# A change to a kernel

A Trainium2 kernel in raw Bass. Each change is traced through the code before it is run; then its result is given, and at the end why.

## The inputs

From the reference program:

~~~python
kernel_name = 'mk_decoder_postln_d1_seqx_r8_bb0b5a'
~~~

The reference program's inputs, by name, type and shape:

~~~text
x: float32 [16, 128, 128]
ctx_1024: float32 [16, 128, 128]
L0_attn_Wq: float32 [128, 128]
L0_attn_bq: float32 [128]
L0_attn_Wk: float32 [128, 128]
L0_attn_bk: float32 [128]
L0_attn_Wv: float32 [128, 128]
L0_attn_bv: float32 [128]
L0_attn_Wo: float32 [128, 128]
L0_attn_bo: float32 [128]
L0_attn_Weq: float32 [128, 128]
L0_attn_beq: float32 [128]
L0_attn_Wek: float32 [128, 128]
L0_attn_bek: float32 [128]
L0_attn_amp_w: float32 [16, 128]
L0_attn_amp_b: float32 [16]
L0_attn_ph_w: float32 [16, 128]
L0_attn_ph_b: float32 [16]
L0_attn_mix_w: float32 [16, 8, 8]
L0_attn_mix_b: float32 [16, 8]
L0_attn_ln_g: float32 [128]
L0_attn_ln_b: float32 [128]
L0_xattn_Wq: float32 [128, 128]
L0_xattn_bq: float32 [128]
L0_xattn_Wk: float32 [128, 128]
L0_xattn_bk: float32 [128]
L0_xattn_Wv: float32 [128, 128]
L0_xattn_bv: float32 [128]
L0_xattn_Wo: float32 [128, 128]
L0_xattn_bo: float32 [128]
L0_ffn_gate_w: float32 [16, 128]
L0_ffn_w1: float32 [16, 128, 64]
L0_ffn_w3: float32 [16, 128, 64]
L0_ffn_w2: float32 [16, 64, 128]
~~~

## The kernel

This version passes the check below. Parts that the changes do not touch are left out, as marked.

~~~python
import math
from contextlib import ExitStack
import concourse.bass as bass
from concourse import mybir
F32 = mybir.dt.float32
BF16 = mybir.dt.bfloat16
U8 = mybir.dt.uint8
ACT = mybir.ActivationFunctionType
ALU = mybir.AluOpType
AX = mybir.AxisListType
NB = 16
S = 128
D = 128
H = 16
HD = D // H
# ... lines 16 to 19 left out
SCALE = 1.0 / math.sqrt(HD)
ENT = 0.5
DECAY = 0.1
SUP = 0.3
GH = 4
NG = H // GH
NM = NG // 2
Q_PART = (0, 1, 2, 0, 1, 0)
# ... lines 28 to 33 stand in the diff
WQ, WEQ, WK, WEK, WV, WO, XQ, XK, XV, XO = range(10)
VSZ = 2 * D + 2 * H
class Batch:
    def __init__(self, pair, par):
        self.pair, self.par = pair, par
        self.n = pair * 2 + par
    def back(self, lag):
        p = self.par - lag
        return Batch(self.pair + p // 2, p % 2)
# ... lines 43 to 45 left out
class Batch2(Batch):
    def __init__(self, quad, k):
        super().__init__(quad * 2 + k // 2, k % 2)
        self.quad, self.buf = quad, k
    def back(self, lag):
        k = self.buf - lag
        return Batch2(self.quad + k // 4, k % 4)
def slot_batch(n):
    return Batch2(n // 4, n % 4)
def head(g, j):
    return 2 * GH * (g // 2) + 2 * j + g % 2
def unit_back(b, g, lag):
    q = g - lag
    return b.back(-(q // NG)), q % NG
def build(nc, a, k, out):
    with ExitStack() as ctx:
        def sb(name, shape, dt=F32):
            return ctx.enter_context(nc.sbuf_tensor(name, shape, dt))
        def sem(name):
            return ctx.enter_context(nc.semaphore(name))
        ident = sb("ident", [128, 128])
        neg_ident = sb("neg_ident", [128, 128], BF16)
        ident_bf = sb("ident_bf", [128, 128], BF16)
        decay = sb("decay", [128, S])
        head_mask = sb("head_mask", [128, H])
# ... lines 71 to 75 left out
        mix_bd_n = sb("mix_bd_n", [128, H, HD])
        mix_bd = sb("mix_bd", [128, D])
        bv_cols = sb("bv_cols", [128, 128])
        wqk1 = sb("wqk1", [128, 2, 2, HD, H])
# ... lines 80 to 94 left out
        x_t = sb("x_t", [128, NB * S])
        c_t = sb("c_t", [128, NB * S])
# ... lines 97 to 100 left out
        ph_t = sb("ph_t", [128, 6, NB, H])
        coef = sb("coef", [128, 2, NB, H])
# ... lines 103 to 109 left out
        pf = sb("pf", [128, 2, 2, S])
        rest = sb("rest", [128, 2, 2, S])
        parts = [sb(f"parts{p}", [128, 2, 3, 2, S], BF16) for p in range(2)]
        stk = [sb(f"stk{p}", [128, 2, H, 2, S], BF16) for p in range(2)]
        stk2 = [stk[k % 2][:].rearrange("p a h u t -> p a (h u t)")[:, :, k // 2 * H * S:k // 2 * H * S + H * S]
                .rearrange("p a (h t) -> p a h t", t=S) for k in range(4)]
        scr1 = nc.dram_tensor("parts1_dram", (NB, 2, NP, 128, 2, S), BF16, kind="Internal").ap()
        scr2 = nc.dram_tensor("parts2_dram", (NB, 2, NP, 128, S), BF16, kind="Internal").ap()
        by_part = [parts[p][:].rearrange("p a c u t -> p (a c) u t") for p in range(2)]
        HIGH, MIDDLE, LOWEST = slice(0, 6, 5), slice(1, 5, 3), slice(2, 4)
        vmix = [sb(f"vmix{p}", [128, H // 2, 3, 2 * HD]) for p in range(2)]
        mixa = sb("mixa", [128, D])
        mixb = sb("mixb", [128, D])
        mixc = sb("mixc", [128, D])
# ... lines 124 to 130 stand in the diff
        rden = sb("rden", [128, H])
        attn_o = sb("attn_o", [128, D])
        attn_ot = sb("attn_ot", [128, D])
        res = sb("res", [128, D])
        res1 = [sb(f"res1{p}", [128, D]) for p in range(2)]
        res2 = [sb(f"res2{p}", [128, D]) for p in range(2)]
# ... lines 137 to 140 left out
        zero_col = sb("zero_col", [128, 1])
# ... lines 142 to 149 left out
        shares_t = sb("shares_t", [128, 2, S])
        shares_dram = nc.dram_tensor("shares_dram", (2, NE, NB // 2 * S), F32, kind="Internal").ap()
        scratch = stk[0][:].rearrange("p a h u t -> p (a h u t)").bitcast(F32)
# ... lines 153 to 155 left out
        share = [stk[1][:].rearrange("p a h u t -> p (a h u t)").bitcast(F32)[:, TC * kk:TC * kk + TC] for kk in range(KC)]
# ... lines 157 to 164 left out
        bank = [ctx.enter_context(nc.psum_tensor(f"bank{i}", [128, 512], F32)) for i in range(8)]
# ... lines 166 to 183 left out
        class Layer:
            def __init__(self, n, kinds):
                self.kinds = kinds
                self.stack_step = 16 * 2
                self.spill_step = 16 * 5
                self.proj_done = sem(f"proj_done{n}")
                self.proj_ev = sem(f"proj_ev{n}")
                self.ent_ev = sem(f"ent_ev{n}")
                self.high = sem(f"high{n}")
                self.rest = sem(f"rest{n}")
# ... lines 194 to 200 stand in the diff
                self.maxed = sem(f"maxed{n}")
                self.top_t = sem(f"top_t{n}")
                self.top_t_ev = sem(f"top_t_ev{n}")
                self.shifted = sem(f"shifted{n}")
                self.exped = sem(f"exped{n}")
                self.turned = sem(f"turned{n}")
# ... lines 207 to 212 left out
                self.normed = sem(f"normed{n}")
                self.norm_step = sem(f"norm_step{n}")
                self.o_t = sem(f"o_t{n}")
                self.o_t_ev = sem(f"o_t_ev{n}")
                self.o_out = sem(f"o_out{n}")
                self.tail = sem(f"tail{n}")
# ... lines 219 to 225 stand in the diff
        centre = sem("centre")
        gain = sem("gain")
        summed = sem("summed")
        sum_stats = sem("sum_stats")
        sum_mv = sem("sum_mv")
        turn1 = sem("turn1")
# ... lines 232 to 255 left out
        FT = 10
# ... lines 257 to 268 left out
        def _(sp):
            sp.dma_start(ident[:], k["ident"]).then_inc(in_const, 16)
            def load_x(c, done):
                sp.dma_start(x_tok[:, 4 * c:4 * c + 4, :],
# ... lines 273 to 275 left out
            for i, n in enumerate(names):
                sp.dma_start(wn[:, i, :], a[n]).then_inc(in_qk if i < 4 else in_w, 16)
# ... lines 278 to 281 left out
            for c in range(4):
                sp.dma_start(c_tok[:, 4 * c:4 * c + 4, :],
                             a["ctx_1024"][4 * c:4 * c + 4].rearrange("b t d -> t b d")).then_inc(in_c, 16)
            def load_ffn():
                sp.dma_start(w1[:].rearrange("p (e i) -> p e i", e=NE),
                             a["L0_ffn_w1"].rearrange("e h i -> h e i")).then_inc(in_ffn, 16)
                sp.dma_start(w3[:].rearrange("p (e i) -> p e i", e=NE),
                             a["L0_ffn_w3"].rearrange("e h i -> h e i")).then_inc(in_ffn, 16)
                sp.dma_start(w2[:], a["L0_ffn_w2"].rearrange("(c e) i h -> (e i) c h", e=2)).then_inc(in_ffn, 16)
            def spill(L, b):
                sp.wait_ge(L.low, b.n + 1)
                if L is L1:
                    src = by_part[b.par].rearrange("p k u t -> p k (u t)")
                    dst = scr1[bass.ds(b.n, 1)].rearrange("b a s p u t -> p (b a) s (u t)")
                else:
                    src = by_part[b.par][:, :, 0, :]
                    dst = scr2[bass.ds(b.n, 1)].rearrange("b a s p t -> p (b a) s t")
                for side in range(2):
                    sp.dma_start(dst[:, side, 0:3], src[:, 3 * side:3 * side + 3]).then_inc(L.spilled[b.par], 16)
                    sp.dma_start(dst[:, side, 3:5], src[:, 4 * side:4 * side + 2]).then_inc(L.spilled[b.par], 16)
                sp.dma_start(dst[:, :, 5], src[:, HIGH]).then_inc(L.spilled[b.par], 16)
            def stack1(b, half):
                if half == 0:
                    sp.wait_ge(L1.spilled[b.par], b.pair * L1.spill_step + L1.spill_step)
                if not isinstance(b.n, int) or b.n >= 2:
                    sp.wait_ge(L1.scores, NG * b.n - NG - NM + NM * half)
                src = scr1[bass.ds(b.n, 1)].rearrange("b a s (f h) u t -> a (b s f) h (u t)", h=H)
                dst = stk[b.par][:].rearrange("p a h u t -> p a h (u t)")
                at = H // 2 * half
# ... lines 311 to 325 stand in the diff
                    if b.back(-1).live:
                        spill(L1, b.back(-1))
                    if isinstance(p, int) and p == 0:
# ... lines 329 to 334 stand in the diff
            with sp.Fori(1, NB // 2 - 1) as p:
                pair1(p)
            pair1(NB // 2 - 1)
# ... lines 338 to 346 stand in the diff
                quad2(q)
            quad2(3)
            def spill_shares(half):
                sp.wait_ge(route_ev, half + 1)
                sp.dma_start(shares_dram[half].rearrange("e (b t) -> (e b) t", t=S), shares_t[:, half, :]
                             ).then_inc(shares_out, 16)
                sp.wait_ge(shares_out, half * 16 + 16)
            def load_share(c, kk):
                if c >= 1:
                    sp.wait_ge(weighted, (c - 1) * KC + kk + 1)
                at = TC * (c % 2)
                for e in range(2):
                    sp.dma_start(share[kk][INTER * e:INTER * e + INTER, :],
                                 shares_dram[c // 2, 2 * kk + e, at:at + TC].unsqueeze(0).broadcast_to([INTER, TC])
                                 ).then_inc(shared[kk], 16)
            def store(c):
                sp.wait_ge(ftail, c * FT + FT)
                sp.dma_start(out[c * 4:c * 4 + 4].rearrange("b t d -> t b d"), fout[:]).then_inc(stored, 16)
            spill_shares(0)
            sp.wait_ge(L2.shifted, NG * NB)
# ... lines 367 to 374 left out
            sp.wait_ge(stored, 16 * NCH)
        @block.gpsimd
        def _(pool):
            def rows(dst, src):
                n = src.shape[0]
                pool.dma_start(dst, src.unsqueeze(0).broadcast_to([128, n])).then_inc(in_rows, 16)
            for r, n in enumerate(("L0_attn_bq", "L0_attn_beq", "L0_attn_bk", "L0_attn_bek", "L0_xattn_bq",
                                   "L0_xattn_bk", "L0_attn_bv")):
                pool.dma_start(bias_rows[r:r + 1, :], a[n].unsqueeze(0)).then_inc(in_bias, 16)
            rows(row_in[:, 0:D], a["L0_attn_bv"])
            rows(row_in[:, D:2 * D], a["L0_attn_mix_b"].rearrange("h o -> (h o)"))
            rows(row_in[:, 2 * D:2 * D + H], a["L0_attn_amp_b"])
            rows(row_in[:, 2 * D + H:VSZ], a["L0_attn_ph_b"])
# ... lines 388 to 392 left out
            pool.memset(stk[1][:].rearrange("p a h u t -> p (a h u t)").bitcast(F32), 0.0).then_inc(zeroed[1], 1)
            pool.memset(minus_half[:], -0.5)
            pool.memset(eps_col[:], EPS)
            pool.memset(zero_col[:], 0.0)
# ... lines 397 to 410 left out
            def mix_values(b):
                if isinstance(b.n, int) and b.n == 0:
                    pool.wait_ge(gate_step, 12)
                if not isinstance(b.n, int) or b.n >= 2:
                    pool.wait_ge(L1.pv, NM * b.n - NM)
                row = vsz[:, bass.ds(b.n, 1), :].rearrange("p b n -> p (b n)")
                val = row[:, 0:D]
                sup = row[:, D:2 * D].rearrange("p (h f) -> p h f", f=HD)
                c1 = coef[:, 0, bass.ds(b.n, 1), :].rearrange("p b h -> p (b h)").unsqueeze(2)
                c2 = coef[:, 1, bass.ds(b.n, 1), :].rearrange("p b h -> p (b h)").unsqueeze(2)
                ma = mixa[:].rearrange("p (h f) -> p h f", f=HD)
                mb = mixb[:].rearrange("p (h f) -> p h f", f=HD)
                pool.tensor_tensor(ma, sup, c1.broadcast_to([128, H, HD]), ALU.mult).then_inc(L1.v_step, 1)
                pool.tensor_tensor(mb[:, :, 1:HD], sup[:, :, 0:HD - 1], c2.broadcast_to([128, H, HD - 1]),
# ... lines 425 to 427 left out
                pool.tensor_tensor(mixc[:], mixa[:], mixb[:], ALU.add).then_inc(L1.v_step, 1)
                pool.wait_ge(L1.v_step, b.n * 4 + 4)
                pool.tensor_tensor(vmix[b.par][:, :, 0:3:2, 0:HD],
                                   mixc[:].rearrange("p (a e f) -> p a e f", e=2, f=HD),
                                   val.rearrange("p (a e f) -> p a e f", e=2, f=HD), ALU.add).then_inc(L1.v_ready, 1)
            def inverse_root(b, which):
# ... lines 434 to 439 left out
                c = slice(which, which + 1)
                pool.tensor_tensor(veps[:, c], mv[:, which, 1:2], eps_col[:, 0:1], ALU.add
                                   ).then_inc(root_step[which], 1)
                pool.tensor_tensor(neg_mean[:, c], zero_col[:, 0:1], mv[:, which, 0:1], ALU.subtract
# ... lines 444 to 448 left out
            def gain_and_sum(b):
# ... lines 450 to 454 left out
                pool.tensor_tensor(res2[b.par][:], gained[:], xl_all[:, bass.ds(b.n, 1), :].rearrange("p b n -> p (b n)"),
                                   ALU.add).then_inc(summed, 1)
# ... lines 457 to 484 left out
            pool.tensor_tensor(xb_all[:], x_tok[:], bo1[:].unsqueeze(1).broadcast_to([128, NB, D]),
                               ALU.add).then_inc(pool_set, 1)
            pool.tensor_tensor(xl_all[:], x_tok[:], ln_b[:].unsqueeze(1).broadcast_to([128, NB, D]),
                               ALU.add).then_inc(pool_set, 1)
# ... lines 489 to 495 left out
            def residual_bias(lo, hi):
                pool.wait_ge(x1_out, hi)
                pool.tensor_tensor(xb_all[:, lo:hi, :], x1[:, lo:hi, :],
                                   bo2[:].unsqueeze(1).broadcast_to([128, hi - lo, D]), ALU.add).then_inc(xb2, 1)
            def values2(b):
                if isinstance(b.n, int) and b.n < 2:
                    pool.wait_ge(L1.pv, NM * NB)
                    pool.wait_ge(v2_ready, 4)
                else:
                    pool.wait_ge(L2.pv, NM * b.n - NM)
                pool.tensor_copy(vmix[b.par][:, :, 0:3:2, 0:HD],
                                 v2_all[:, bass.ds(b.n, 1), :].rearrange("p b (a e f) -> p (b a) e f", e=2, f=HD)
                                 ).then_inc(L2.v_ready, 1)
            def slot2(b):
                if b.back(5).live:
                    power(L2, b.back(5), 0, 4, 1, TAIL2)
                if b.back(-3).live:
                    remainder(L2, b.back(-3))
                if b.back(1).live:
                    values2(b.back(1))
                if b.back(-3).live:
                    lowest(L2, b.back(-3))
# ... lines 518 to 566 left out
        def _(pe):
            def project1(b, side):
                if side == 0 and (not isinstance(b.n, int) or b.n >= 1):
                    pe.wait_ge(L1.proj_ev, b.n * 2)
                    pe.wait_ge(L1.ent_ev, b.n * 2)
                xt = x_t[:, bass.ds(b.n * S, S)]
                for ent in range(2):
                    m = pe.matmul(bank[6][:, 256 * side + 128 * ent:256 * side + 128 * ent + 128],
                                  wqk1[:, side, ent, :, :].rearrange("p f h -> p (f h)"), xt, start=True, stop=True)
                if side == 1:
                    m.then_inc(L1.proj_done, 1)
            def project2(b):
                if not isinstance(b.n, int) or b.n >= 1:
                    pe.wait_ge(L2.proj_ev, b.n * 2)
                    if not isinstance(b.n, int) or b.n >= 5:
                        pe.wait_ge(L2.top_t_ev, b.n - 4)
                pe.matmul(bank[6][:, 0:128], xw_t[:, 0, :], x_t[:, bass.ds(b.n * S, S)], start=True, stop=True)
                pe.matmul(bank[6][:, 128:256], xw_t[:, 1, :], c_t[:, bass.ds(b.n * S, S)],
# ... lines 585 to 590 stand in the diff
                    pe.wait_ge(L1.picked, u - 1)
                for j in range(GH):
                    m = pe.matmul(bank[E_BANK[g % 2]][:, 128 * j:128 * j + 128], stk[b.par][:, 0, head(g, j), 1, :],
                                  stk[b.par][:, 1, head(g, j), 1, :], start=True, stop=True)
                m.then_inc(L1.ent_scores, 1)
            def score(b, g):
                u = b.n * NG + g
                if not isinstance(u, int) or u >= 2:
                    pe.wait_ge(L1.exped, u - 1)
                for j in range(GH):
                    m = pe.matmul(bank[g % 2][:, 128 * j:128 * j + 128], stk[b.par][:, 0, head(g, j), 0, :],
                                  stk[b.par][:, 1, head(g, j), 0, :], start=(j == 0), stop=True,
                                  skip_group_check=True)
                m.then_inc(L1.scores, 1)
            def subtract_max(b, g):
                u = b.n * NG + g
                pe.wait_ge(L1.maxed, u + 1)
                pe.matmul(bank[g % 2][:].rearrange("p (h t) -> p h t", h=GH), neg_ident[:],
                          shift[:, g % 2, :].unsqueeze(2).broadcast_to([128, GH, S]),
                          start=False, stop=True, skip_group_check=True).then_inc(L1.shifted, 1)
            def turn(b, g):
                u = b.n * NG + g
                pe.wait_ge(L1.exped, u + 1)
                if not isinstance(u, int) or u >= 1:
                    pe.wait_ge(L1.turned_ev, u)
                for j in range(GH):
                    t = pe.transpose(bank[3][:, 128 * j:128 * j + 128], prob[g % 2][:, j, :], ident[:])
# ... lines 618 to 625 stand in the diff
                    m = pe.matmul(bank[S2_BANK[g % 2]][:, 128 * j:128 * j + 128], stk2[b.buf][:, 0, head(g, j), :],
                                  stk2[b.buf][:, 1, head(g, j), :], start=True, stop=True)
# ... lines 628 to 635 stand in the diff
                    pe.wait_ge(L2.top_t_ev, b.n)
                pe.transpose(bank[6][0:H, 256:256 + S // 2].bitcast(BF16), top[:, b.par, :], ident_bf[:]
                             ).then_inc(L2.top_t, 1)
            def score_t(b, g):
# ... lines 640 to 656 stand in the diff
                pe.wait_ge(done, b.n * NG + 2 * m + 2)
                if m == 0:
                    pe.wait_ge(L.v_ready, b.n + 1)
                    if not isinstance(b.n, int) or b.n >= 1:
                        pe.wait_ge(L.pv_ev, b.n)
                    elif L is L2:
                        pe.wait_ge(L1.pv_ev, NB)
                for j in range(GH):
                    for e in range(2):
                        w = pe.matmul(bank[4][32 * j:32 * j + 32, 128 * m:128 * m + 128],
                                      vmix[b.par][:, head(2 * m, j) // 2, e:e + 2, :].rearrange("p e f -> p (e f)"),
                                      prob_t[2 * m + e][:, j, :], start=(e == 0), stop=(e == 1),
                                      skip_group_check=True)
                w.then_inc(L.pv, 1)
            def to_tokens(L, b, steps):
# ... lines 672 to 676 left out
                for m in range(NM):
# ... lines 678 to 689 left out
            def unit1(bb, g):
# ... lines 691 to 707 left out
                for lag, stage in ((1, subtract_max), (2, turn)):
                    ub, ug = unit_back(b, g, lag)
                    if ub.live:
                        stage(ub, ug)
                if g == 1 and b3.live:
                    to_tokens(L1, b3, TAIL1)
            def slot1(p, par):
                for g in range(NG):
                    unit1(Batch(p, par), g)
            def pair1(p):
# ... lines 718 to 740 stand in the diff
                for g in range(NG):
                    unit2(bb, g)
            pe.wait_ge(in_const, 16)
            pe.wait_ge(in_qk, 4 * 16)
            for i, w in enumerate((WQ, WEQ, WK, WEK)):
# ... lines 746 to 808 left out
            def begin2(n, g):
                if (n, g) == (13, 0):
                    pe.wait_ge(L1.proj_ev, 2 * NB)
# ... lines 812 to 819 left out
                if n in (14, 15, 16) and g == 0:
                    pe.wait_ge(v2_ready, n - 13)
                    project2(Batch2(0, n - 14))
                if n in (14, 15, 16) and g == 2:
                    pe.wait_ge(L2.proj_ev, 2 * n - 26)
# ... lines 825 to 835 left out
            def turn_shares(half, to):
                pe.wait_ge(route, (half + 1) * RT_STEPS)
                pe.transpose(bank[to][:, 0:128], shares[:, half, :, :].rearrange("p e b -> p (e b)"), ident[:]
# ... lines 839 to 859 left out
                for g in range(NG):
                    unit1(Batch(n // 2, n % 2), g)
                    begin2(n, g)
            for n in range(NB + 1, NB + 3):
                for g in range(NG):
# ... lines 865 to 870 stand in the diff
                    if (n, g) == (NB + 1, 2):
                        turn_x1(1)
                if n == NB + 1:
                    pe.wait_ge(turn1_ev, 2)
            out_product(L1, Batch(NB // 2 - 1, 1), wo_t[:])
# ... lines 876 to 885 left out
            pe.wait_ge(L2.exped, NG * NB)
            pe.wait_ge(in_ffn, 3 * 16)
            def up(c, kk):
                u = c * KC + kk
                late = not isinstance(u, int) or u >= 2
                xt = x_t[:, bass.ds(c * TC, TC)]
# ... lines 892 to 899 left out
            def down_product(c, kk):
# ... lines 901 to 904 left out
                for t in range(4):
                    m = pe.matmul(bank[4 + c % 2][:, 128 * t:128 * t + 128], actt[u % 3][:, 128 * t:128 * t + 128],
                                  w2[:, kk, :], start=(kk == 0 and t == 0), stop=(kk == KC - 1),
                                  skip_group_check=True)
# ... lines 909 to 938 left out
        def _(act):
# ... lines 940 to 944 left out
            def take_projection(L, b, decayed):
# ... lines 946 to 949 left out
                at = 256 if decayed else 128
                act.activation(pf[:, 0, 0, :], bank[6][:, 0:128], ACT.Identity, bias=bias_q[:, layer:layer + 1],
                               scale=SCALE).then_inc(L.proj_ev, 1)
                col = 2 if decayed else 5
                act.activation(pf[:, 1, 0, :], bank[6][:, at:at + 128], ACT.Identity,
                               bias=bias_t[:, col:col + 1]).then_inc(L.proj_ev, 1)
                if decayed:
                    act.activation(pf[:, 0, 1, :], bank[6][:, 128:256], ACT.Identity, bias=bias_q[:, 2:3],
                                   scale=SCALE * ENT).then_inc(L.ent_ev, 1)
                    act.activation(pf[:, 1, 1, :], bank[6][:, 384:512], ACT.Identity,
                                   bias=bias_t[:, 3:4]).then_inc(L.ent_ev, 1)
            def high(L, b, decayed):
                act.wait_ge(L.proj_ev, b.n * 2 + 2)
                if decayed:
                    act.wait_ge(L.ent_ev, b.n * 2 + 2)
                if not isinstance(b.n, int) or b.n >= 2:
                    act.wait_ge(L.spilled[b.par], b.pair * L.spill_step)
                act.copy(by_part[b.par][:, HIGH, L.kinds, :], pf[:, :, L.kinds, :]).then_inc(L.high, 1)
            def middle(L, b):
                act.wait_ge(L.rest, b.n + 1)
                act.copy(by_part[b.par][:, MIDDLE, L.kinds, :], rest[:, :, L.kinds, :]).then_inc(L.mid, 1)
            def exponent(L, b, g):
                u = b.n * NG + g
                act.wait_ge(L.shifted, u + 1)
                if not isinstance(u, int) or u >= 2:
                    act.wait_ge(L.turned, u - 1)
                act.activation(prob[g % 2][:].rearrange("p h t -> p (h t)"), bank[g % 2][:], ACT.Exp
                               ).then_inc(L.exped, 1)
            def exponent2(b, g):
                u = b.n * NG + g
                act.wait_ge(L2.shifted, u + 1)
                if not isinstance(u, int) or u >= 4:
                    act.wait_ge(L2.pv, b.n * NM + g // 2 - 1)
                else:
                    act.wait_ge(L1.pv, NM * NB)
                act.activation(prob_t[g][:].rearrange("p h t -> p (h t)"), bank[2 + g % 2][:], ACT.Exp
# ... lines 986 to 996 stand in the diff
                if not isinstance(u, int) or u >= 4:
                    act.wait_ge(L.pv, b.n * NM + g // 2 - 1)
                act.copy(prob_t[g][:].rearrange("p h t -> p (h t)"), bank[3][:]).then_inc(L.turned_ev, 1)
            def take_pv(L, b):
                act.wait_ge(L.pv, b.n * NM + NM)
# ... lines 1002 to 1005 left out
                act.copy(pvs[:].rearrange("p m t -> p (m t)"), bank[4][:, 0:256]).then_inc(L.pv_ev, 1)
            def take_out(L, b):
# ... lines 1008 to 1012 left out
                act.copy(attn_ot[:], bank[7][:, 0:128]).then_inc(L.o_t_ev, 1)
            def centre_rows(b):
# ... lines 1015 to 1017 left out
                act.activation(centred[:], res1[b.par][:], ACT.Identity, bias=neg_bias[:, 0:1], scale=rstd[:, 0:1]
                               ).then_inc(centre, 1)
            def norm_x1(b):
                act.wait_ge(root[1], b.n + 1)
                act.activation(x1[:, bass.ds(b.n, 1), :].rearrange("p b n -> p (b n)"), res2[b.par][:], ACT.Identity,
                               bias=neg_bias[:, 1:2], scale=rstd[:, 1:2]).then_inc(x1_out, 1)
            def unit1(bb, g):
# ... lines 1025 to 1029 left out
                for lag, stage in ((1, exponent), (2, take_turned)):
                    ub, ug = unit_back(b, g, lag)
# ... lines 1032 to 1041 left out
                if g == 2 and bb.back(4).live:
                    centre_rows(bb.back(4))
            def slot1(p, par):
                for g in range(NG):
                    unit1(Batch(p, par), g)
            def pair1(p):
# ... lines 1048 to 1064 stand in the diff
                if g == 3 and bb.back(-3).live:
                    middle(L2, bb.back(-3))
            def slot2(bb):
                for g in range(NG):
                    unit2(bb, g)
            def take_x(c):
                act.wait_ge(pe_set, PE_X[c])
                act.copy(x_t[:, 512 * c:512 * c + 512], bank[X_BANK[c]][:]).then_inc(act_set, 1)
            def take_c(c):
                act.wait_ge(pe_set, PE_C + c + 1)
                act.copy(c_t[:, 512 * c:512 * c + 512], bank[C_BANK[c]][:]).then_inc(act_set, 1)
# ... lines 1076 to 1086 left out
            act.activation(ph_t[:, 0], vsz[:, :, 2 * D:2 * D + H], ACT.Tanh, scale=0.5).then_inc(gate_step, 1)
            act.activation(ph_t[:, 1], vsz[:, :, 2 * D + H:VSZ], ACT.Tanh).then_inc(gate_step, 1)
            act.wait_ge(gate_step, 2)
            act.activation(ph_t[:, 3], ph_t[:, 1], ACT.Abs, scale=math.pi / 2).then_inc(gate_step, 1)
            act.activation(ph_t[:, 2], ph_t[:, 1], ACT.Sin, scale=math.pi / 2).then_inc(gate_step, 1)
            act.wait_ge(gate_step, 4)
            act.activation(ph_t[:, 4], ph_t[:, 3], ACT.Sin, scale=-1.0, bias=half_pi[:, 0:1]).then_inc(gate_step, 1)
# ... lines 1094 to 1096 left out
            def take_chunk(c, frm, made, done):
                act.wait_ge(made, c + 1)
                act.copy(x_t[:, 512 * c:512 * c + 512], bank[frm][:]).then_inc(done, 1)
            def begin2(n, g):
                if (n, g) == (13, 2):
                    take_chunk(0, 6, turn1, turn1_ev)
                if (n, g) == (14, 0):
                    act.wait_ge(L1.rest, NB)
                    for p in range(2):
                        act.wait_ge(L1.spilled[p], NB // 2 * L1.spill_step)
# ... lines 1107 to 1114 left out
            def take_shares(half, frm):
                act.wait_ge(route_t, half + 1)
                act.copy(shares_t[:, half, :], bank[frm][:, 0:128]).then_inc(route_ev, 1)
# ... lines 1118 to 1174 left out
        def _(dve):
            made = [0]
            def step(ins):
                made[0] += 1
                ins.then_inc(dve_set, 1)
                return made[0]
            def after(n):
                dve.wait_ge(dve_set, n)
            def carry(n=0):
# ... lines 1184 to 1190 stand in the diff
            assert n == DV_BIAS
            dve.wait_ge(pe_set, PE_QK)
            for i in range(4):
                n = step(dve.tensor_copy(wqk1[:, i // 2, i % 2, :, :],
                                         bank[0][:, 128 * i:128 * i + 128].rearrange("p (h f) -> p f h", f=HD)))
            assert n == DV_QK
# ... lines 1197 to 1205 left out
            n = step(dve.tensor_tensor(mix_bd_n[:], mix_n[:].unsqueeze(1).broadcast_to([128, H, HD]),
                                       head_mask[:].unsqueeze(2).broadcast_to([128, H, HD]), ALU.mult))
# ... lines 1208 to 1212 left out
            step(dve.tensor_scalar(neg_ident[:], ident[:], -1.0, None, ALU.mult))
# ... lines 1214 to 1217 left out
            for i in range(2):
                step(dve.tensor_copy(xw_t[:, i, :].rearrange("p (f h) -> p f h", h=H),
# ... lines 1220 to 1232 left out
            n = step(dve.tensor_tensor(row_bias[:, D:2 * D], bank[0][:, 128:256], row_in[:, D:2 * D], ALU.add))
            assert n == DV_WALL
            after(n)
            for b in range(NB):
                dve.wait_ge(pe_set, PE_VSZ + b + 1)
                n = step(dve.tensor_tensor(vsz[:, b, :], bank[b % 4][:, 0:VSZ], row_bias[:], ALU.add))
            assert n == DV_END
            def mixing_factors():
                dve.wait_ge(gate_step, 5)
                dve.tensor_scalar(ph_t[:, 5], ph_t[:, 0], SUP / 2, SUP / 2, ALU.mult, ALU.add).then_inc(gate_step, 1)
# ... lines 1243 to 1245 left out
                dve.tensor_scalar(ph_t[:, 3], ph_t[:, 3], -2.0, 1.0, ALU.mult, ALU.add).then_inc(gate_step, 1)
# ... lines 1247 to 1251 left out
            def pick(L, b, g):
# ... lines 1253 to 1257 left out
                dve.tensor_tensor(decayed_e[:, g % 2], bank[E_BANK[g % 2]][:].rearrange("p (h t) -> p h t", h=GH),
                                  decay[:].unsqueeze(1).broadcast_to([128, GH, S]), ALU.mult).then_inc(L.picked, 1)
            def maximum(b, g):
# ... lines 1261 to 1263 left out
                if not isinstance(u, int) or u >= 2:
                    dve.wait_ge(L1.shifted, u - 1)
                carry(3)
                with nc.allow_low_precision(reason="the shift cancels"):
                    for j in range(GH):
                        m = dve.tensor_tensor_reduce(
                            out=bank[g % 2][:, 128 * j:128 * j + 128], in0=bank[g % 2][:, 128 * j:128 * j + 128],
                            in1=decayed_e[:, g % 2, j, :], scale=1.0, scalar=-3.0e38, op0=ALU.add, op1=ALU.max,
                            accum_out=shift[:, g % 2, j:j + 1])
                m.then_inc(L1.maxed, 1)
            def maximum2(b, g):
                dve.wait_ge(L2.scores, b.n * NG + g + 1)
                if g == 0 and (not isinstance(b.n, int) or b.n >= 2):
                    dve.wait_ge(L2.top_t, b.n - 1)
                with nc.allow_low_precision(reason="the shift cancels"):
                    dve.tensor_reduce(top[:, b.par, GH * g:GH * g + GH],
                                      bank[S2_BANK[g % 2]][:].rearrange("p (h t) -> p h t", h=GH),
                                      AX.X, ALU.max).then_inc(L2.maxed, 1)
            def divide(L, b):
# ... lines 1283 to 1290 left out
                dve.tensor_tensor(attn_o[:].rearrange("p (h f) -> p h f", f=HD), o[:, :, 0:HD],
                                  rden[:].unsqueeze(2).broadcast_to([128, H, HD]), ALU.mult).then_inc(L.normed, 1)
            def moments(L, b, which, src, steps, first):
                dve.wait_ge(L.tail, b.n * steps + first)
                dve.bn_stats(stats[:, which, :], src).then_inc(L.tail, 1)
# ... lines 1296 to 1299 left out
                dve.tensor_scalar(veps[:, which:which + 1], mv[:, which, 1:2], EPS, None, ALU.add
                                  ).then_inc(L.tail, 1)
            def residual(L, b, steps):
# ... lines 1303 to 1305 left out
                dve.tensor_tensor(res[:], bank[7][:, 128:256],
                                  xb_all[:, bass.ds(b.n, 1), :].rearrange("p b n -> p (b n)"),
                                  ALU.add).then_inc(L.tail, 1)
            def norm_out(L, b, which, src, dst, steps, need):
                dve.wait_ge(L.rstd, need)
                dve.tensor_scalar(dst[:, bass.ds(b.n, 1), :].rearrange("p b n -> p (b n)"), src,
# ... lines 1312 to 1322 left out
            def add_residual(b):
# ... lines 1324 to 1326 left out
                dve.tensor_tensor(res1[b.par][:], bank[7][:, 128:256],
                                  xb_all[:, bass.ds(b.n, 1), :].rearrange("p b n -> p (b n)"),
                                  ALU.add).then_inc(L1.tail, 1)
# ... lines 1330 to 1339 left out
            def normalise(b):
# ... lines 1341 to 1344 left out
                dve.tensor_tensor(attn_o[:].rearrange("p (h f) -> p h f", f=HD), o[:, :, 0:HD],
                                  rden[:].unsqueeze(2).broadcast_to([128, H, HD]), ALU.mult).then_inc(L1.normed, 1)
# ... lines 1347 to 1371 left out
                    unit1(p, par, g)
            def pair1(p):
                for par in range(2):
                    slot1(p, par)
            def unit2(bb, g):
# ... lines 1377 to 1385 stand in the diff
                    c = bb.back(5)
                    norm_out(L2, c, 0, res[:], x2, TAIL2, c.n + 1)
                if g == 3 and bb.back(4).live:
                    moments(L2, bb.back(4), 0, res[:], TAIL2, 1)
                if n in (15, 16) and NG * (n - 15) + g < 7:
# ... lines 1391 to 1394 left out
            def values(c):
                dve.wait_ge(v2_mm, c + 1)
                dve.tensor_tensor(v2_all[:, 4 * c:4 * c + 4, :],
                                  bank[6][:].rearrange("p (b n) -> p b n", b=4),
                                  bv2[:].unsqueeze(1).broadcast_to([128, 4, D]), ALU.add).then_inc(v2_ready, 1)
# ... lines 1400 to 1423 left out
            def route_stage(n, lo, hi, at):
                def by_expert(t):
                    return t.unsqueeze(2).broadcast_to([128, hi - lo, NE])
                r = [rt[:, i, lo:hi, :] for i in range(8)]
                q = [rsm[:, i, lo:hi] for i in range(4)]
                if n == 0:
                    lg = bank[at][:, 0:(hi - lo) * NE].rearrange("p (b e) -> p b e", e=NE)
# ... lines 1431 to 1433 left out
                elif n == 1:
# ... lines 1435 to 1438 left out
                    fourth = r8[:, lo:hi, TOPK - 1:TOPK].broadcast_to([128, hi - lo, NE])
                    rstep(dve.tensor_tensor(r[2], r[1], fourth, ALU.is_gt))
                    rstep(dve.tensor_tensor(r[3], r[1], fourth, ALU.is_equal))
                elif n == 2:
                    rstep(dve.tensor_reduce(q[1], r[2], AX.X, ALU.add))
                    rstep(dve.tensor_scalar(q[2], q[1], -1.0, float(TOPK), ALU.mult, ALU.add))
# ... lines 1445 to 1451 left out
                elif n == 5:
                    rstep(dve.tensor_tensor(r[6], r[6], r[3], ALU.mult))
                    rstep(dve.tensor_tensor(r[6], r[6], r[2], ALU.add))
                    rstep(dve.tensor_tensor(r[6], r[6], r[1], ALU.mult))
                else:
                    rstep(dve.tensor_reduce(q[3], r[6], AX.X, ALU.add))
# ... lines 1458 to 1460 left out
            def scan(r, src, sh, dst):
                rstep(dve.tensor_copy(r[dst][:, :, 0:sh], r[src][:, :, 0:sh]))
                rstep(dve.tensor_tensor(r[dst][:, :, sh:NE], r[src][:, :, sh:NE], r[src][:, :, 0:NE - sh], ALU.add))
# ... lines 1464 to 1482 left out
            def finish(c, part):
                at = c * FT
                if part == 0:
                    dve.wait_ge(down, c * KC + KC)
                    dve.tensor_tensor(fres[:], bank[4 + c % 2][:].rearrange("p (b n) -> p b n", b=4),
                                      x2[:, bass.ds(c * 4, 4), :], ALU.add).then_inc(ftail, 1)
                    dve.wait_ge(ftail, at + 1)
# ... lines 1490 to 1495 left out
                    dve.wait_ge(ftail, at + 5)
                    dve.tensor_scalar(fveps[:], fmv[:, :, 1], EPS, None, ALU.add).then_inc(ftail, 1)
# ... lines 1498 to 1523 left out
_OUTS = [((NB, S, D), "float32")]
def kernel(**inputs):
    import numpy as _np
    import concourse.bacc as _bacc
    from concourse import mybir as _mybir
    from concourse.bass_utils import run_bass_kernel_spmd as _run
    pos = _np.arange(S, dtype=_np.float64)
    p = _np.arange(128)
    consts = {
# ... lines 1533 to 1538 stand in the diff
    for name in inputs:
        v = _np.ascontiguousarray(inputs[name])
        arrays[f"in_{name}_dram"] = v
        args[name] = nc.dram_tensor(f"in_{name}_dram", v.shape, _mybir.dt.from_np(v.dtype), kind="ExternalInput").ap()
    for name, v in consts.items():
        v = _np.ascontiguousarray(v.astype(_np.float32))
# ... lines 1545 to 1547 left out
    for i, (shape, dtype) in enumerate(_OUTS):
        outs.append(nc.dram_tensor(f"out_{i}_dram", shape, _mybir.dt.from_np(_np.dtype(dtype)), kind="ExternalOutput").ap())
# ... lines 1550 to 1552 left out
~~~

## The check

Each version is built for the chip and then run in the instruction-level simulator with its race detector on. The run must end, and the outputs must be finite and agree with the reference within bounds. A version can fail by a data race, a semaphore race, a deadlock, NaN or inf, wrong values, a read of memory that it has not written, or a refusal by the build. The simulator fills memory that was never written with NaN and refuses most reads of bytes that still belong to an earlier tile.

## Change 1, to the kernel above

~~~diff
--- before.py
+++ after.py
@@ -28,6 +28,7 @@
 K_PART = (2, 1, 0, 1, 0, 0)
 NP = len(Q_PART)
 R = NP * HD
+MAX_ROWS = slice(64, 64 + H)
 KC = NE * INTER // 128
 TC = 512
 NCH = NB * S // TC
@@ -124,7 +125,7 @@
         decayed_e = sb("decayed_e", [128, 2, GH, S])
         shift = sb("shift", [128, 2, GH], BF16)
         top = sb("top", [128, 2, H], BF16)
-        top_t = sb("top_t", [128, 2, S], BF16)
+        top_t = sb("top_t", [H, 2, S], BF16)
         prob = [sb(f"prob{p}", [128, GH, S]) for p in range(2)]
         prob_t = [sb(f"prob_t{g}", [128, GH, S]) for g in range(NG)]
         pvs = sb("pvs", [128, NM, S])
@@ -194,7 +195,7 @@
                 self.mid = sem(f"mid{n}")
                 self.low = sem(f"low{n}")
                 self.spilled = [sem(f"spilled{n}{p}") for p in range(2)]
-                self.stacked = [sem(f"stacked{n}{p}") for p in range(4)]
+                self.stacked = [sem(f"stacked{n}{p}") for p in range(4 * n)]
                 self.ent_scores = sem(f"ent_scores{n}")
                 self.scores = sem(f"scores{n}")
                 self.picked = sem(f"picked{n}")
@@ -219,7 +220,10 @@
                 self.var_eps = sem(f"var_eps{n}")
                 self.rstd = sem(f"rstd{n}")
         L1, L2 = Layer(1, slice(0, 2)), Layer(2, slice(0, 1))
-        zeroed = [sem("zeroed0"), sem("zeroed1"), sem("zeroed2")]
+        zeroed = [sem("zeroed0"), sem("zeroed1")]
+        ones_in = sem("ones_in")
+        cleared = sem("cleared")
+        max_row = [sem("max_row0"), sem("max_row1")]
         TAIL1, TAIL2 = 3, 5
         root = [sem("root0"), sem("root1")]
         root_step = [sem("root_step0"), sem("root_step1")]
@@ -311,15 +315,21 @@
                 for side in range(2):
                     sp.dma_start(dst[0:R, side, at:at + H // 2], src[side, :, at:at + H // 2]
                                  ).then_inc(L1.stacked[2 * b.par + half], 16)
-            def stack2(b):
-                sp.wait_ge(L2.spilled[b.par], b.pair * L2.spill_step + L2.spill_step)
+            def stack2(b, half):
+                if half == 0:
+                    sp.wait_ge(L2.spilled[b.par], b.pair * L2.spill_step + L2.spill_step)
                 if not isinstance(b.n, int) or b.n >= 4:
-                    sp.wait_ge(L2.shifted, NG * b.n - 3 * NG)
+                    sp.wait_ge(L2.shifted, NG * b.n - 4 * NG + NM + NM * half)
                 else:
                     sp.wait_ge(L1.scores, NG * NB - (NG if b.n == 0 else 0))
-                src = scr2[bass.ds(b.n, 1)].rearrange("b a s (f h) t -> a (b s f) h t", h=H)
-                for side in range(2):
-                    sp.dma_start(stk2[b.buf][0:R, side], src[side]).then_inc(L2.stacked[b.buf], 16)
+                src = scr2[bass.ds(b.n, 1)].rearrange("b a s (f h) t -> (b s f) a h t", h=H)
+                at = H // 2 * half
+                sp.dma_start(stk2[b.buf][0:R, :, at:at + H // 2], src[:, :, at:at + H // 2]
+                             ).then_inc(L2.stacked[2 * b.buf + half], 16)
+            def clear_maxima(b):
+                sp.wait_ge(L2.shifted, NG * b.n - 3 * NG)
+                sp.dma_start(stk2[b.buf][MAX_ROWS, 0].rearrange("p h t -> p (h t)").bitcast(F32), k["zeros"]
+                             ).then_inc(cleared, 16)
             def pair1(p):
                 for par in range(2):
                     b = Batch(p, par)
@@ -329,6 +339,11 @@
                         sp.wait_ge(zeroed[par], 1)
                     stack1(b, 0)
                     stack1(b, 1)
+            for par in range(2):
+                sp.wait_ge(zeroed[par], 1)
+                sp.dma_start(stk[par][MAX_ROWS, 1].rearrange("p h u t -> p (h u t)").bitcast(F32)
+                             .rearrange("p (k n) -> p k n", k=2),
+                             k["own_row"].unsqueeze(1).broadcast_to([H, 2, H * S // 2])).then_inc(ones_in, 16)
             spill(L1, Batch(0, 0))
             pair1(0)
             load_ffn()
@@ -338,9 +353,12 @@
             def quad2(q):
                 for i4 in range(4):
                     b = Batch2(q, i4)
+                    stack2(b, 0)
+                    stack2(b, 1)
+                    if not isinstance(b.n, int) or b.n >= 4:
+                        clear_maxima(b)
                     if b.back(-1).live:
                         spill(L2, b.back(-1))
-                    stack2(b)
             spill(L2, Batch2(0, 0))
             quad2(0)
             with sp.Fori(1, 3) as q:
@@ -585,6 +603,8 @@
                           start=True, stop=True).then_inc(L2.proj_done, 1)
             def entangled_score(b, g):
                 u = b.n * NG + g
+                if isinstance(u, int) and u == 0:
+                    pe.wait_ge(ones_in, 32)
                 if g in (0, 2):
                     pe.wait_ge(L1.stacked[2 * b.par + g // 2], b.pair * L1.stack_step + L1.stack_step)
                 if not isinstance(u, int) or u >= 2:
@@ -618,8 +638,10 @@
                 t.then_inc(L1.turned, 1)
             def score2(b, g):
                 u = b.n * NG + g
-                if g == 0:
-                    pe.wait_ge(L2.stacked[b.buf], b.quad * L2.stack_step + L2.stack_step)
+                if g in (0, 2):
+                    pe.wait_ge(L2.stacked[2 * b.buf + g // 2], b.quad * 16 + 16)
+                if g == 0 and (not isinstance(b.n, int) or b.n >= 4):
+                    pe.wait_ge(cleared, b.n * 16 - 48)
                 if not isinstance(u, int) or u >= 2:
                     pe.wait_ge(L2.maxed, u - 1)
                 for j in range(GH):
@@ -628,8 +650,8 @@
                 m.then_inc(L2.scores, 1)
             def turn_top(b):
                 pe.wait_ge(L2.maxed, b.n * NG + NG)
-                if not isinstance(b.n, int) or b.n + 5 <= NB:
-                    pe.wait_ge(L2.proj_ev, b.n * 2 + 10)
+                if not isinstance(b.n, int) or b.n + 4 <= NB:
+                    pe.wait_ge(L2.proj_ev, b.n * 2 + 8)
                 else:
                     pe.wait_ge(L2.proj_ev, NB * 2)
                 if not isinstance(b.n, int) or b.n >= 1:
@@ -640,17 +662,11 @@
                 u = b.n * NG + g
                 if not isinstance(u, int) or u >= 2:
                     pe.wait_ge(L2.exped, u - 1)
+                if g == 0:
+                    pe.wait_ge(max_row[b.par], b.pair * 16 + 16)
                 for j in range(GH):
-                    pe.matmul(bank[2 + g % 2][:, 128 * j:128 * j + 128], stk2[b.buf][:, 1, head(g, j), :],
-                              stk2[b.buf][:, 0, head(g, j), :], start=(j == 0), stop=True,
-                              skip_group_check=True)
-                if g == 0:
-                    pe.wait_ge(L2.top_t_ev, b.n + 1)
-                for j in range(GH):
-                    h = GH * g + j
-                    m = pe.matmul(bank[2 + g % 2][:, 128 * j:128 * j + 128],
-                                  neg_ident[:, h:h + 1].broadcast_to([128, 128]), top_t[:, b.par, :],
-                                  start=False, stop=True, skip_group_check=True)
+                    m = pe.matmul(bank[2 + g % 2][:, 128 * j:128 * j + 128], stk2[b.buf][:, 1, head(g, j), :],
+                                  stk2[b.buf][:, 0, head(g, j), :], start=True, stop=True)
                 m.then_inc(L2.shifted, 1)
             def weigh(L, b, m):
                 done = L.turned_ev if L is L1 else L.exped
@@ -718,23 +734,22 @@
                 for par in range(2):
                     slot1(p, par)
             def unit2(bb, g):
-                if g == 0 and bb.back(-3).live:
-                    project2(bb.back(-3))
-                sb_, sg_ = unit_back(bb.back(1), g, -2)
-                if sb_.live:
-                    score2(sb_, sg_)
+                if bb.live:
+                    score2(bb, g)
                 tb = bb.back(2)
                 if tb.live:
                     score_t(tb, g)
                 wb, wg = unit_back(tb, g, 2)
                 if wg % 2 == 1 and wb.live:
                     weigh(L2, wb, wg // 2)
+                if g == 0 and bb.back(-3).live:
+                    project2(bb.back(-3))
+                if g == 0 and bb.back(1).live:
+                    turn_top(bb.back(1))
                 if g == 1 and bb.back(4).live:
                     turn_out(L2, bb.back(4), TAIL2)
                 if g == 2 and bb.back(4).live:
                     out_product(L2, bb.back(4), xw_t[:, 3, :])
-                if g == 2 and bb.back(1).live:
-                    turn_top(bb.back(1))
                 if g == 3 and bb.back(3).live:
                     to_tokens(L2, bb.back(3), TAIL2)
             def slot2(bb):
@@ -865,6 +880,8 @@
                     unit1(Batch(n // 2, n % 2), g)
                     if (n, g) == (NB + 1, 0):
                         pe.wait_ge(v2_ready, 4)
+                    if (n, g) == (NB + 1, 0):
+                        pe.wait_ge(L1.exped, NG * NB - 1)
                     if (n, g) == (NB + 1, 2):
                         pe.wait_ge(L1.exped, NG * NB)
                     unit2(slot_batch(n - NB - 1), g)
@@ -986,11 +1003,13 @@
                                ).then_inc(L2.exped, 1)
             def take_top(b):
                 act.wait_ge(L2.top_t, b.n + 1)
-                if isinstance(b.n, int) and b.n == 0:
-                    act.wait_ge(zeroed[2], 1)
                 if not isinstance(b.n, int) or b.n >= 2:
-                    act.wait_ge(L2.shifted, NG * b.n - NG)
-                act.copy(top_t[0:H, b.par, :], bank[6][0:H, 256:256 + S // 2].bitcast(BF16)).then_inc(L2.top_t_ev, 1)
+                    act.wait_ge(max_row[b.par], b.pair * 16)
+                act.activation(top_t[:, b.par, :], bank[6][0:H, 256:256 + S // 2].bitcast(BF16), ACT.Identity,
+                               scale=-1.0).then_inc(L2.top_t_ev, 1)
+                act.wait_ge(L2.top_t_ev, b.n + 1)
+                act.dma_start(stk2[b.buf][MAX_ROWS, 0], top_t[:, b.par, :].unsqueeze(1).broadcast_to([H, H, S])
+                              ).then_inc(max_row[b.par], 16)
             def take_turned(L, b, g):
                 u = b.n * NG + g
                 act.wait_ge(L.turned, u + 1)
@@ -1048,17 +1067,17 @@
                 for par in range(2):
                     slot1(p, par)
             def unit2(bb, g):
-                if g == 3 and bb.back(1).live:
+                if g == 1 and bb.back(1).live:
                     take_top(bb.back(1))
                 if g == 2 and bb.back(3).live:
                     take_pv(L2, bb.back(3))
                 if bb.back(2).live:
                     exponent2(bb.back(2), g)
-                if g == 0 and bb.back(-3).live:
+                if g == 1 and bb.back(-3).live:
                     take_projection(L2, bb.back(-3), False)
                 if isinstance(bb.n, int) and (bb.n, g) == (15, 0):
                     route_exponent(0, NB // 2, 2)
-                if g == 1 and bb.back(-3).live:
+                if g == 2 and bb.back(-3).live:
                     high(L2, bb.back(-3), False)
                 if g == 1 and bb.back(4).live:
                     take_out(L2, bb.back(4))
@@ -1184,7 +1203,6 @@
                 dve.memset(waiter[:, n:n + 1], 0.0)
             dve.memset(stk[0][:].rearrange("p a h u t -> p (a h u t)").bitcast(F32), 0.0).then_inc(zeroed[0], 1)
             step(dve.memset(half_pi[:], math.pi / 2))
-            dve.memset(top_t[:].rearrange("p a t -> p (a t)").bitcast(F32), 0.0).then_inc(zeroed[2], 1)
             dve.wait_ge(in_bias, 7 * 16)
             n = step(dve.tensor_copy(bias_perm[:].rearrange("r (f h) -> r f h", h=H),
                                      bias_rows[:].rearrange("r (h f) -> r f h", f=HD)))
@@ -1377,9 +1395,8 @@
                 n = bb.n if isinstance(bb.n, int) else None
                 if g == 3 and bb.back(4).live:
                     residual(L2, bb.back(4), TAIL2)
-                sb_, sg_ = unit_back(bb.back(1), g, -2)
-                if sb_.live:
-                    maximum2(sb_, sg_)
+                if bb.live:
+                    maximum2(bb, g)
                 if g == 0 and bb.back(4).live:
                     divide(L2, bb.back(4))
                 if g == 1 and bb.back(5).live:
@@ -1533,6 +1550,8 @@
         "ident": _np.eye(128),
         "decay": _np.exp(-DECAY * _np.abs(pos[:, None] - pos[None, :])),
         "head_mask": (p[:, None] // HD == _np.arange(H)[None, :]),
+        "own_row": _np.repeat(_np.eye(H), S // 2, axis=1) * 1.0019378662109375,
+        "zeros": _np.zeros((H, H * S // 2)),
     }
     nc = _bacc.Bacc("TRN2", target_bir_lowering=False, num_devices=1)
     arrays, args, kargs = {}, {}, {}
~~~

### Trace

1. The diff, hunk by hunk.
 - `MAX_ROWS = slice(64, 80)` is added; `top_t` shrinks to 16 partitions.
 - `stacked` becomes 4 (L1) or 8 (L2) semaphores; `zeroed[2]` goes; `ones_in`, `cleared` and `max_row[2]` arrive.
 - SP: `stack2` works in head halves, `clear_maxima` is new, the own-row DMAs go into `stk[0]` and `stk[1]`, and `quad2` stacks, clears, then spills.
 - PE: waits on `ones_in`, on stacked halves, on `cleared` and on `max_row`; `turn_top` waits 2n+8; `score_t` loses its second matmul; the `unit2` order changes; an `L1.exped` wait is added.
 - ACT: `take_top` negates and issues a DMA; `take_projection` and `high` move one g later.
 - DVE: the `top_t` memset goes; `maximum2(bb, g)` runs earlier.
 - Constants `own_row` and `zeros` are added.

2. Arithmetic of the folded maximum. `own_row` is repeat(eye(16), 64) times 1.0019378662109375. That number is the float32 pattern 0x3F803F80, two bf16 ones. Its shape is [16, 1024]; `stk[par][MAX_ROWS, 1]` holds 4096 bf16 = 2048 floats = 2 x 1024. So in either buffer half, row 64+h is one in head h's columns only. Side 0 gets `top_t[h]`, already negated by `scale=-1.0`, in every head column, so the product adds to each head a shift that is the same for every key of a query and cancels in the softmax. R is 6 x 8 = 48, so `dst[0:R]` never meets rows 64 to 79. Values agree.

3. Does layer 1 suffer from the ones? Its side 0 rows 64 to 79 are the memset zeros, and no layer 1 write reaches them, so the term is 0 x 1. The DMAs follow `sp.wait_ge(zeroed[par], 1)`, and `pe.wait_ge(ones_in, 32)` demands the whole count of both.

4. `top_t` without a memset: the old matmul contracted 128 partitions; the new DMA reads only [0:16], written by `act.activation(top_t[:, b.par, :], ...)`. ACT waits `top_t_ev` before its own DMA. For n >= 2, `max_row[b.par]` at pair*16 says that the DMA of n-2 has read its source. The output is bf16 in SBUF and the input a PSUM read, which ScalarE may do.

5. `stack2` halves: batch 4, half 0 waits `shifted` >= 16-16+2 = 2, half 1 waits 4. head(g, j) for g = 0, 1 covers heads 0 to 7, so each half is free when overwritten. Batch 15 gives 46 and 48. Score waits are quad*16+16, one DMA per semaphore per quad, and batch n+4's increment comes after batch n's scoring. Closed.

6. Bank 6: could `turn_top(n)` write while ACT reads a projection? In iteration bb, PE issues `project2(bb+3)` and then `turn_top(bb-1)`, which waits 2(bb-1)+8, batches up to bb+2. Projection bb+3 is read by ACT at g == 1, but `take_top(bb.back(1))` stands before it there and waits `L2.top_t`. ACT is in order, so the read follows the transpose. `project2(bb+3)` waits `top_t_ev` >= bb-1, so the earlier top has been taken. At n = 12 the count is 32 = 2*NB; beyond it the else branch holds.

7. Deadlock? Iteration 1: `turn_top(0)` needs `proj_ev` >= 8, batches 0 to 3; batch 3 is projected at iteration 0, g 0 and taken at g 1. `score_t(bb-2)` needs `max_row` from iteration bb-1. SP batch 4: stack, clear at `shifted` >= 4 (end of iteration 2), then spill 5. `high(7)` at iteration 4 needs spill 5, already released. No cycle appears.

8. Entry to layer 2: at (17, 0) PE waits `L1.exped` 63, yet `score2(0, 1)` runs at g 1 before the wait for 64 at g 2. S2_BANK and the head of `unit1` are left out. The printed 64 at (17, 2) can be met only if unit 63 is shifted by then; `turn` of unit 63 lags `subtract_max` by one g and itself waits `exped` u+1, which plausibly covers g 1. Not decided by printed lines.

9. Row data order. `clear_maxima(n)` waits `shifted` 4(n-3): all of `score_t(n-4)` done. `take_top(n)` writes only after `top_t`, after all four maxima, after all `score2(n)`. `zeros` is [16, 1024] float32 against 2048 bf16. The data path is ordered, provided that the wait on `cleared` means what it says.

10. Does it? Increments: `clear_maxima` adds 16 to the one semaphore `cleared` for each n from 4. Wait: `pe.wait_ge(cleared, b.n * 16 - 48)`, so batch 4 waits 16 and batch 5 waits 32. Clear 4 is issued at `shifted` >= 4, clear 5 at `shifted` >= 8. `shifted` reaches 8 with `score_t(1, 3)` in PE iteration 3. `score2(4, 0)`, which waits 16, comes in iteration 4. Does anything between make SP see clear 4 finished before it issues clear 5? SP's waits there are `L2.low`, `L2.spilled`, and `L2.shifted` 6 and 8; none follows clear 4's completion.

11. So both clears may be in flight when PE waits for 16. The Trainium skill's DMA page states that completion is not FIFO per issuing engine, and that two in-flight DMAs sharing one semaphore can satisfy the first wait with the second's partial counts; one semaphore per in-flight slot is needed. 16 rows spread each clear over 16 engines, so 16 can be made of mixed increments. The same holds at batch 5 (clear 6 at `shifted` >= 12, end of iteration 4; wait 32 in iteration 5), at batch 8, and at batch 14 (clear 15 at 48, end of iteration 13; wait 176 in iteration 14).

12. Contrast `max_row`: split by parity, n and n+2 share one, and ACT waits pair*16 before issuing n+2. Could n+2's DMA come before `score_t(n, 0)` waits? `take_top(n+2)` needs `turn_top(n+2)`, iteration n+3, after `score_t(n)` in iteration n+2. That one is ordered; `cleared` alone lacks such an order.

13. Weighing. Operands, values and slots hold. The fault met first is the wait on `cleared` for batch 4, which clear 4 and clear 5 can meet together. In simulated time clear 4 is likely done long before, so values would probably be right, but a detector that goes by order should report it. The forecast is a semaphore race; the remaining doubt is whether DMAs of one queue are taken as ordered.

Verdict before the run: it fails with a semaphore race (chance of passing: 33 in 100).

### Result

The version passed the check. It also gave the right result on a Trainium2 chip.

## Why change 1 passed

A near version failed with a data race:

~~~text
RaceCondition: Serialization hazard (Pool instruction with Q7 core 4 reading SBUF partitions 64-79 then Pool instruction with Q7 core 0 reading SBUF partitions 64-79): the earlier instruction is Pool instruction #319 and engine Pool is only synchronized with Pool instructions through #318 when the current instruction issues; two Q7 cores both reading, or both writing, the same 16 SBUF partitions at the same time can corrupt data and hang the Pool engine (seen on trn2 hardware). Make the Pool engine wait for the earlier instruction's completion before it issues the current one.
Earlier instruction:
[cut]
~~~

From that version to this one (the hunks that bear on the fault; one other is left out):

~~~diff
--- before.py
+++ after.py
@@ -323,9 +323,12 @@
                 else:
                     sp.wait_ge(L1.scores, NG * NB - (NG if b.n == 0 else 0))
-                src = scr2[bass.ds(b.n, 1)].rearrange("b a s (f h) t -> a (b s f) h t", h=H)
+                src = scr2[bass.ds(b.n, 1)].rearrange("b a s (f h) t -> (b s f) a h t", h=H)
                 at = H // 2 * half
-                for side in range(2):
-                    sp.dma_start(stk2[b.buf][0:R, side, at:at + H // 2], src[side, :, at:at + H // 2]
-                                 ).then_inc(L2.stacked[2 * b.buf + half], 16)
+                sp.dma_start(stk2[b.buf][0:R, :, at:at + H // 2], src[:, :, at:at + H // 2]
+                             ).then_inc(L2.stacked[2 * b.buf + half], 16)
+            def clear_maxima(b):
+                sp.wait_ge(L2.shifted, NG * b.n - 3 * NG)
+                sp.dma_start(stk2[b.buf][MAX_ROWS, 0].rearrange("p h t -> p (h t)").bitcast(F32), k["zeros"]
+                             ).then_inc(cleared, 16)
             def pair1(p):
                 for par in range(2):
@@ -353,4 +356,6 @@
                     stack2(b, 0)
                     stack2(b, 1)
+                    if not isinstance(b.n, int) or b.n >= 4:
+                        clear_maxima(b)
                     if b.back(-1).live:
                         spill(L2, b.back(-1))
@@ -520,12 +525,5 @@
                                  v2_all[:, bass.ds(b.n, 1), :].rearrange("p b (a e f) -> p (b a) e f", e=2, f=HD)
                                  ).then_inc(L2.v_ready, 1)
-            def clear_row(b):
-                pool.wait_ge(L2.shifted, NG * b.n - 3 * NG)
-                zeros = zero_col[MAX_ROWS, 0:1].broadcast_to([H, H * S // 2])
-                pool.tensor_tensor(stk2[b.buf][MAX_ROWS, 0].rearrange("p h t -> p (h t)").bitcast(F32), zeros, zeros,
-                                   ALU.add).then_inc(cleared, 1)
             def slot2(b):
-                if b.back(-1).live and (not isinstance(b.n, int) or b.n >= 3):
-                    clear_row(b.back(-1))
                 if b.back(5).live:
                     power(L2, b.back(5), 0, 4, 1, TAIL2)
@@ -642,7 +640,7 @@
                 u = b.n * NG + g
                 if g in (0, 2):
-                    pe.wait_ge(L2.stacked[2 * b.buf + g // 2], b.quad * L2.stack_step + L2.stack_step)
+                    pe.wait_ge(L2.stacked[2 * b.buf + g // 2], b.quad * 16 + 16)
                 if g == 0 and (not isinstance(b.n, int) or b.n >= 4):
-                    pe.wait_ge(cleared, b.n - 3)
+                    pe.wait_ge(cleared, b.n * 16 - 48)
                 if not isinstance(u, int) or u >= 2:
                     pe.wait_ge(L2.maxed, u - 1)
~~~

The easiest place to break was the one `cleared` semaphore that every clear raises. `pe.wait_ge(cleared, b.n * 16 - 48)` is sound only if clear n has landed before clear n+1 is issued. The order in `quad2` gives this: `clear_maxima(b)`, then `spill(L2, b.back(-1))`, and next trip `stack2`, whose half 0 waits `b.pair * L2.spill_step + L2.spill_step` on `spilled`. For n = 4: clear 4, spill 5, full wait on spill 5, then clear 5. The DMA page supplies the rule: a semaphore increment lands only after every earlier write from its SDMA engine. The 128-partition spills use all 16 engines, so their full count also covers clear 4's data and increments.

The near version cleared with `pool.tensor_tensor` on `MAX_ROWS`. Counted from start partition 64, Q7 core 0 reads partitions 64-79; a preceding Pool instruction, likely one starting at 0, has core 4 there. The message's rule is that two cores must not read, or write, the same 16 partitions at once; Pool had been synchronized only through #318. `clear_row` waited on `L2.shifted`, not on its Pool predecessor. Clearing by DMA from SP removes that Pool instruction. The message's pair is cut.

The trace in hindsight. Step 10 went wrong: "none follows clear 4's completion". It listed `L2.spilled` among SP's waits but never asked where spill 5 stands on the queue. It is issued after clear 4, and `stack2(5, 0)` waits for its whole count before clear 5. The engine-by-engine ordering of semaphore writes then makes clear 4 complete.

Step 11 took a sound warning from the DMA page (shared semaphore, completion not FIFO) and applied it where the two DMAs are never in flight together; its cases for batches 5, 8 and 14 fall the same way. Step 12's "`cleared` alone lacks such an order" is false too. That the race detector reasons by this same rule is likely, not shown by a message.

No step asked why the rows are cleared by DMA instead of on Pool, where the near version failed; the trace could close that in a line, since this change adds no Pool instruction.

To carry over. When several DMAs of one queue share a semaphore and each uses all 16 SDMA engines, look for a full wait, between two of them, on another DMA of that queue, issued after the first, that also uses all 16. When a Pool instruction with a nonzero start partition is added, check that a wait for the earlier one's completion, or an explicit drain, stands on Pool between it and each Pool instruction, before or after it, in which another Q7 core also reads, or also writes, the same 16 partitions.
